# A change to a kernel

A Trainium2 kernel in raw Bass. Each change is traced through the code before it is run; then its result is given, and at the end why.

## The inputs

From the reference program:

~~~python
kernel_name = 'mk_recurrent_d2_jaxref_r4_2d5036'
~~~

The reference program's inputs, by name, type and shape:

~~~text
L0_attn_x: float32 [8, 1024, 256]
L0_attn_W: float32 [256, 768]
L0_ffn_gate_w: float32 [8, 256]
L0_ffn_wg: float32 [8, 256, 64]
L0_ffn_wu: float32 [8, 256, 64]
L0_ffn_wd: float32 [8, 64, 256]
L1_attn_W_qkv: float32 [256, 768]
L1_attn_W_out: float32 [256, 256]
L1_attn_b_out: float32 [256]
L1_ffn_attn_mask: bool [1024, 1024]
L1_ffn_Wg: float32 [256, 16]
L1_ffn_Wq: float32 [16, 256, 64]
L1_ffn_bq: float32 [16, 64]
L1_ffn_Wkv: float32 [16, 256, 128]
L1_ffn_bkv: float32 [16, 128]
L1_ffn_Wo: float32 [16, 64, 256]
L1_ffn_bo: float32 [256]
L1_ffn_ln_g: float32 [256]
L1_ffn_ln_b: float32 [256]
~~~

## The kernel

This version passes the check below. Parts that the changes do not touch are left out, as marked.

~~~python
from contextlib import ExitStack
import concourse.bass as bass
from concourse import mybir
F32 = mybir.dt.float32
F32R = mybir.dt.float32r
BF16 = mybir.dt.bfloat16
I32 = mybir.dt.int32
U32 = mybir.dt.uint32
ALU = mybir.AluOpType
ACT = mybir.ActivationFunctionType
AX_X = mybir.AxisListType.X
P = 128
# ... lines 13 to 30 left out
def program(nc, x, W, gate_w, wg, wu, wd, W_qkv, W_out, b_out, ln_g, ln_b, out):
    z = Names()
    z.B, z.L, z.D = x.shape
    z.E, _, z.DE = wg.shape
    z.KD = z.D // P
# ... lines 36 to 40 left out
    z.UT = 2
# ... lines 42 to 45 left out
    with ExitStack() as whole:
        z.whole = whole
        def sb(name, shape, dt=F32):
            return whole.enter_context(nc.sbuf_tensor(name, shape, dt))
        z.scattered, z.x_loaded = (
            [whole.enter_context(nc.semaphore(f"{name}{i}")) for i in range(count)]
            for name, count in (("scattered", 8), ("x_loaded", 4)))
        z.loaded = [[whole.enter_context(nc.semaphore(f"loaded{u}_{i}")) for i in range(4)] for u in range(2)]
        (z.q_full, z.kv_split, z.v_ready, z.zsum_ready, z.zinv_ready, z.rows_ready, z.index_ready,
         z.turned_ready, z.turned_copied, z.set_up) = (
            whole.enter_context(nc.semaphore(f"value_{name}")) for name in
            "q_full kv_split v_ready zsum_ready zinv_ready rows_ready index_ready turned_ready turned_copied set_up".split())
# ... lines 58 to 62 left out
        z.ident = sb("ident", [P, P])
        z.minus_one = sb("minus_one", [P, 1])
        z.ones_b = sb("ones_b", [P, P], BF16)
        z.before = sb("before", [P, P], BF16)
# ... lines 67 to 72 left out
        z.res = sb("res", [P, z.TILES, z.D])
# ... lines 74 to 81 left out
        first = first_layer(nc, z, W, gate_w, wg, wu, wd)
# ... lines 83 to 96 left out
        def _(sp):
            for stage in (first, moe, second):
                stage[0](sp)
        @block.tensor
        def _(pe):
# ... lines 102 to 104 left out
        def _(act):
# ... lines 106 to 108 left out
        def _(dve):
# ... lines 110 to 112 left out
        def _(pool):
            for stage in (first, moe, second):
                stage[4](pool)
def scope(nc, z, ctx, stage):
    def sb(name, shape, dt=F32):
        return ctx.enter_context(nc.sbuf_tensor(name, shape, dt))
    def ps(name, shape):
        return ctx.enter_context(nc.psum_tensor(name, shape, F32))
    def sems(names):
        return {n: z.whole.enter_context(nc.semaphore(f"{stage}_{n}")) for n in names.split()}
    return sb, ps, sems
def pipeline(eng, first, step, last, units, slots, tail=1):
    for n in range(first, slots):
        step(n, n % slots, n // slots)
    with eng.Fori(1, units // slots - tail) as r:
        for i in range(slots):
            step(r * slots + i, i, r)
    for n in range(units - tail * slots, last + 1):
        step(n, n % slots, n // slots)
# ... lines 132 to 135 left out
def parked(z, v):
    return z.res[:, z.UT * v:z.UT * v + z.UT, :].rearrange("p t d -> p (t d)").rearrange("p (k t) -> p k t", k=z.KD)
# ... lines 138 to 151 left out
def scale_values(nc, act, z, p, banks):
    act.wait_ge(z.zinv_ready, p + 1)
    for t in range(z.UT):
        nc.scalar.activation(z.res[:, z.UT * ORDER[p] + t, :], banks[:, t, 0:z.D], ACT.Copy,
# ... lines 156 to 159 left out
def first_layer(nc, z, W, gate_w, wg, wu, wd):
    KD, D, E, NK, NV = z.KD, z.D, z.E, z.NK, z.NV
    UT = z.UT
# ... lines 163 to 166 left out
    X_SLOTS, TWO = 4, 2
# ... lines 168 to 170 left out
    with ExitStack() as ctx:
        sb, ps, sems = scope(nc, z, ctx, "first")
# ... lines 173 to 177 left out
        w_s = sb("w_s", [P, KD, 3 * D])
# ... lines 179 to 197 left out
        xn = sb("xn", [P, SLOTS, UT, D])
        xn2 = sb("xn2", [P, TWO, 2, UT, D], F32R)
        xt2 = sb("xt2", [P, TWO, 2, KD, UT * P], F32R)
        kf = sb("kf", [P, TWO, UT, D])
        ones_s, tri_s, causal_s = (kf[:, 0].rearrange("p t d -> p (t d)")[:, k * P:(k + 1) * P] for k in range(3))
        gate_s = sb("gate_s", [E, D])
        gate_c = sb("gate_c", [E, D])
        k2 = sb("k2", [P, TWO, 2, UT, D], F32R)
        logit = sb("logit", [P, TWO, CT, E])
        best = sb("best", [P, TWO, CT])
        tied = sb("tied", [P, TWO, CT, E])
        lead = sb("lead", [P, TWO, CT])
        pick = sb("pick", [P, TWO, CT, E], BF16)
        row = sb("row", [P, TWO, CT, E])
        row_f = sb("row_f", [P, TWO, CT])
# ... lines 213 to 219 stand in the diff
        k_ps = ps("k1_ps", [P, UT, 512])
# ... lines 221 to 227 stand in the diff
                 "q_exp best_found ties_found ties_ranked lead_found picked counted "
                 "row_based row_masked row_found row_ready row_kept base_moved sums_done m_rounded m_split kv_ready "
                 "kv_rounded q_rounded q_split tables_made")
        w_loaded = [z.whole.enter_context(nc.semaphore(f"w_loaded{i}")) for i in range(3)]
        x_loaded = z.x_loaded
        scattered = z.scattered
        x_units = z.x.rearrange("b (n u p) d -> (b n) p u d", u=UT, p=P)
        def there(n, least=0):
            return not isinstance(n, int) or least <= n < UNITS
        at = lambda i, ahead: (i + ahead) % SLOTS
        CHUNKS = UNITS // CU
        def chunk_counted(n, i, r):
            c = CHUNKS - 2 if n == UNITS - 2 else CHUNKS - 1 if n == UNITS else None
            if n >= UNITS - 2:
                return None if c is None else (c, c % TWO, c % (SLOTS // CU))
            if (i - COUNT_LAG) % CU == 0 and there(n - COUNT_LAG):
                s = (i - COUNT_LAG) // CU
                return r * (SLOTS // CU) + s, s % TWO, s % (SLOTS // CU)
            return None
        def row_closed(n, i, r):
            if (i - 1) % ROW == 0 and there(n - ROW - 1):
                return r * TWO + (i - 1) // ROW - 1
            return None
        def run(eng, first, step, last):
            for n in range(first, last + 1):
                step(n, n % SLOTS, n // SLOTS)
        assert len(BESIDE_STEPS) == SPLIT
        value_of = {n: p for p, n in enumerate(BESIDE_STEPS)}.get
# ... lines 256 to 261 stand in the diff
        def kv_row(b, part):
            return kv2[:, bass.ds(b - SPLIT_ROWS[0], 1), part]
        weights = ((wq[:], w_s[:, :, 0:D]), (wkg[:, :, :, 0:D], w_s[:, :, D:2 * D]), (wkg[:, :, :, D:NK], gate_ps),
                   (wv[:, :, :, 0:D], w_s[:, :, 2 * D:3 * D]))
        def load_sorted(eng, u):
            eng.wait_ge(g["xn_ready"], UNITS)
            for i in range(SLOTS):
                eng.wait_ge(scattered[i], 16 * UT * UNITS // SLOTS)
            eng.wait_ge(g["tables_made"], 1)
            for i in range(X_SLOTS):
                load_tile(eng, z, i, i, u)
        z.first_sems, z.load_sorted = g, load_sorted
        def sync(sp):
            def load_weights(parts):
                for part in parts:
# ... lines 277 to 283 stand in the diff
                if there(m):
                    if there(m, X_SLOTS):
                        sp.wait_ge(g["xn_ready"], m - X_SLOTS + 1)
                    sp.dma_start(xa[:, at(i, 5) % X_SLOTS], x_units[m]).then_inc(x_loaded[at(i, 5) % X_SLOTS], 16)
                if isinstance(m, int) and m in (0, 1):
                    load_weights((0, 1) if m == 0 else (2,))
                if isinstance(m, int) and m == 4:
                    for k in range(KD):
                        for half, src in ((0, wg), (1, wu)):
                            sp.dma_start(z.wgu[:, k, :, half * z.DE:(half + 1) * z.DE],
                                         src[:, k * P:(k + 1) * P, :].rearrange("e p d -> p e d")).then_inc(g["moe_w_loaded"], 16)
                    for half in range(2):
                        sp.dma_start(z.wdn[half * z.DE:(half + 1) * z.DE], wd.rearrange("e d h -> d e h")).then_inc(g["moe_w_loaded"], 16)
                    sp.wait_ge(g["zeroed"], 1)
                    for e in range(E):
                        sp.dma_start(z.sorted_dram.ap()[e * z.REGION:e * z.REGION + P, :], zeros).then_inc(g["zeros_stored"], 16)
                if isinstance(m, int) and m == 8:
                    sp.wait_ge(g["split"], 4)
                    for half, src in ((0, wg), (1, wu)):
                        sp.dma_start(gu_end[:, :, half * z.DE:(half + 1) * z.DE], src[:, D - 1, :].partition_broadcast(P)).then_inc(g["moe_w_loaded"], 16)
            run(sp, -5, step, UNITS - 1)
            sp.wait_ge(g["zeros_stored"], 16 * E)
        def tensor(pe):
            def turn(n, i):
                if there(n):
# ... lines 309 to 311 left out
                    for k in range(KD):
                        for t in range(UT):
                            m = nc.tensor.transpose(t_ps[:, k, t * P:(t + 1) * P], xn[:, i, t, k * P:(k + 1) * P], z.ident[:])
                    m.then_inc(g["t_ready"], 1)
            def q(n, i, r):
                if there(n):
                    pe.wait_ge(g["t_split"], n + 1)
                    if there(n, 1):
                        pe.wait_ge(z.q_full, n)
                    for j in range(KD):
                        for k in range(KD):
                            m = mm3(nc, q_ps[:, j, :], [wq[:, a, k, j * P:(j + 1) * P] for a in range(2)],
                                    [xt2[:, i % TWO, a, k, :] for a in range(2)], j == 0 and k == 0, k == KD - 1, skip_group_check=True)
                    m.then_inc(g["q_ready"], 1)
            def keys(n, i, r):
                if there(n):
# ... lines 328 to 332 left out
                    for t in range(UT):
                        for k in range(KD):
                            m = mm3(nc, k_ps[:, t, 0:NK], [xt2[:, i % TWO, a, k, t * P:(t + 1) * P] for a in range(2)],
                                    [wkg[:, a, k, :] for a in range(2)], k == 0, k == KD - 1, skip_group_check=True)
                        if t == 0:
                            count(n, i, r)
                    m.then_inc(g["k_ready"], 1)
            def count(n, i, r):
                counted = chunk_counted(n, i, r)
                if counted:
                    c, s, _ = counted
# ... lines 344 to 350 left out
            def sums(n, i, r):
                if there(n):
# ... lines 353 to 357 left out
                    for t in range(UT):
                        st, en = first and t == 0, last and t == UT - 1
                        kk = [k2[:, i % TWO, a, t, :] for a in range(2)]
                        for j in range(KD):
                            m = mm3(nc, m_ps[:, j, 0:D], [xn2[:, i % TWO, a, t, j * P:(j + 1) * P] for a in range(2)], kk,
                                    st, en, skip_group_check=True)
                    m.then_inc(g["sums_done"], 1)
            def kv(n, i, r):
                b = row_closed(n, i, r)
                if b is not None:
                    if isinstance(b, int) and b == 0:
                        pe.wait_ge(g["split"], 4)
# ... lines 370 to 375 left out
                        for k in range(KD):
                            m = mm3(nc, kv_bank(b)[:, j, 0:NV], [m2[:, a, k, j * P:(j + 1) * P] for a in range(2)],
                                    [wv[:, a, k, :] for a in range(2)], k == 0, k == KD - 1, skip_group_check=True)
                    m.then_inc(g["kv_ready"], 1)
            def values(n):
                p = value_of(n)
                if p is not None:
                    banks = v_ps
                    pe.wait_ge(z.kv_split, (n - 1) // ROW)
                    pe.wait_ge(g["q_split"], p + 1)
                    if p:
                        pe.wait_ge(z.rows_ready, UT * p)
                    for t in range(UT):
                        for j in range(KD):
# ... lines 390 to 412 stand in the diff
            sums(UNITS - 1, SLOTS - 1, UNITS // SLOTS - 1)
            pe.wait_ge(z.q_full, UNITS)
            pe.wait_ge(g["t_split"], UNITS)
            whole_values(nc, pe, z, TAIL[1], tail_banks(TAIL[1]), SPLIT)
            pe.wait_ge(g["k_read"], UNITS)
            pe.wait_ge(g["base_moved"], CHUNKS)
            whole_values(nc, pe, z, TAIL[2], tail_banks(TAIL[2]), SPLIT)
            kv(UNITS + 1, 1, UNITS // SLOTS)
        def scalar(act):
            def norm_apply(n, i):
                if there(n):
                    act.wait_ge(g["shift_ready"], n + 1)
                    if there(n, SLOTS):
                        act.wait_ge(scattered[i], (n - i) * (16 * UT // SLOTS))
# ... lines 427 to 440 left out
            def exp_q(n, i):
                if there(n):
                    act.wait_ge(g["q_ready"], n + 1)
                    if isinstance(n, int) and n == UNITS - 1:
                        act.wait_ge(g["zeros_stored"], 16 * E)
                    nc.scalar.activation(z.res[:, bass.ds(UT * n, UT), :], tq_ps[:, 1].rearrange("p (t d) -> p t d", t=UT), ACT.Exp,
                                         bias=z.minus_one[:]).then_inc(g["q_exp"], 1)
            def exp_keys(n, i):
                if there(n):
# ... lines 450 to 452 left out
                    nc.scalar.activation(kf[:, i % TWO], k_ps[:, :, 0:D], ACT.Exp, bias=z.minus_one[:]).then_inc(g["k_exp"], 1)
            def round_keys(n, i):
                if there(n):
                    act.wait_ge(g["k_full"], n + 1)
                    if there(n, TWO):
                        act.wait_ge(g["sums_done"], n - TWO + 1)
                    nc.scalar.activation(k2[:, i % TWO, 0], kf[:, i % TWO], ACT.Copy).then_inc(g["k_rounded"], 1)
            def round_sums(n, i, r):
                if row_closed(n, i, r) is not None:
                    act.wait_ge(g["sums_done"], n - 1)
                    nc.scalar.activation(m2[:, 0], m_ps[:, :, 0:D], ACT.Copy).then_inc(g["m_rounded"], 1)
            def round_kv(n, i, r):
                b = row_closed(n, i, r)
                if b is not None:
# ... lines 467 to 470 left out
                    else:
                        nc.scalar.activation(kv_row(b, 0), bank.unsqueeze(1), ACT.Copy).then_inc(g["kv_rounded"], 1)
# ... lines 473 to 477 left out
                    act.wait_ge(z.q_full, ORDER[p] + 1)
                    if p >= Q_SLOTS:
                        act.wait_ge(z.v_ready, p - Q_SLOTS + 1)
                    nc.scalar.activation(qs[:, p % Q_SLOTS, 0], parked(z, ORDER[p]), ACT.Copy).then_inc(g["q_rounded"], 1)
            def round_weights(which):
                for k in which:
                    dst, src = weights[k]
                    if src is gate_ps:
                        act.wait_ge(g["gate_turned"], 1)
                    else:
                        act.wait_ge(g["centred"], min(k + 1, 3))
                    nc.scalar.activation(dst[:, 0], src, ACT.Copy).then_inc(g["rounded"], 1)
            def step(n, i, r):
                begin = isinstance(n, int) and n <= 0
# ... lines 492 to 512 stand in the diff
            round_kv(UNITS + 1, 1, UNITS // SLOTS)
            rows(TAIL[1])
            rows(TAIL[2])
        def vector(dve):
            def norm_stats(n, i):
                if there(n):
                    s = i % X_SLOTS
                    dve.wait_ge(x_loaded[s], (n - s) * (16 // X_SLOTS) + 16)
                    for t in range(UT):
                        nc.vector.bn_stats(stats[:, s, t], xa[:, s, t, :]).then_inc(g["stats_done"], 1)
            def stats_complete(n, i):
                if there(n):
                    dve.wait_ge(g["stats_done"], UT * n + UT)
            def find_moments(n, i):
# ... lines 527 to 539 left out
            def split_turned(n, i):
                if there(n):
                    dve.wait_ge(g["t_rounded"], n + 1)
                    nc.vector.tensor_tensor(xt2[:, i % TWO, 1], t_ps[:], xt2[:, i % TWO, 0].bitcast(F32), ALU.subtract).then_inc(g["t_split"], 1)
            def fill_q(n, i):
                if there(n):
                    f = z.res[:, bass.ds(UT * n, UT), :]
                    dve.wait_ge(g["q_exp"], n + 1)
                    nc.vector.scalar_tensor_tensor(f, f, 1.0, tq_ps[:, 1].rearrange("p (t d) -> p t d", t=UT), ALU.min, ALU.max).then_inc(z.q_full, 1)
            def fill_keys(n, i):
                if there(n):
                    f = kf[:, i % TWO]
                    dve.wait_ge(g["k_exp"], n + 1)
                    nc.vector.scalar_tensor_tensor(f, f, 1.0, k_ps[:, :, 0:D], ALU.min, ALU.max).then_inc(g["k_full"], 1)
                    nc.vector.tensor_copy(logit[:, i // CU % TWO, i % CU * UT:i % CU * UT + UT, :], k_ps[:, :, D:NK]).then_inc(g["k_read"], 1)
            def split_keys(n, i):
                if there(n):
                    dve.wait_ge(g["k_rounded"], n + 1)
                    nc.vector.tensor_tensor(k2[:, i % TWO, 1], kf[:, i % TWO], k2[:, i % TWO, 0].bitcast(F32), ALU.subtract).then_inc(g["k_split"], 1)
            def route_and_place(n, i, r):
                routed = (r * (SLOTS // CU) + i // CU + 1, i // CU % TWO) if there(n) and i % CU == CU - 1 else None
                counted = chunk_counted(n, i, r)
                if counted:
                    c, s, u = counted
                    dve.wait_ge(g["counted"], c + 1)
                    if not (isinstance(c, int) and c == 0):
                        dve.wait_ge(g["base_moved"], c)
                    nc.vector.tensor_tensor(row[:, s], count_ps[:, 0:CT * E].rearrange("p (t e) -> p t e", e=E),
                                            z.next_row[:].unsqueeze(1).to_broadcast([P, CT, E]), ALU.add).then_inc(g["row_based"], 1)
# ... lines 569 to 576 left out
                if routed:
                    dve.wait_ge(g["best_found"], rc)
                    nc.vector.tensor_tensor(tied[:, rs], logit[:, rs], best[:, rs].unsqueeze(2).to_broadcast([P, CT, E]), ALU.is_equal).then_inc(g["ties_found"], 1)
# ... lines 580 to 593 left out
                if routed:
                    dve.wait_ge(g["lead_found"], rc)
                    nc.vector.tensor_tensor(pick[:, rs], tied[:, rs], lead[:, rs].unsqueeze(2).to_broadcast([P, CT, E]), ALU.is_equal).then_inc(g["picked"], 1)
# ... lines 597 to 601 left out
            def split_sums(n, i, r):
                b = row_closed(n, i, r)
                if b is not None:
                    dve.wait_ge(g["m_rounded"], b + 1)
                    nc.vector.tensor_tensor(m2[:, 1], m_ps[:, :, 0:D], m2[:, 0].bitcast(F32), ALU.subtract).then_inc(g["m_split"], 1)
            def split_kv(n):
                b = row_closed(n, n % SLOTS, n // SLOTS)
                if b is not None and not whole(b):
                    dve.wait_ge(g["kv_rounded"], b)
                    nc.vector.tensor_tensor(kv_row(b, 1), kv_bank(b)[:, :, 0:NV].unsqueeze(1), kv_row(b, 0).bitcast(F32), ALU.subtract).then_inc(z.kv_split, 1)
            def divisors(p):
                if p is not None:
                    invert_sums(nc, dve, z, p, tail_banks(p))
            def split_next(p):
                if p is not None:
                    dve.wait_ge(g["q_rounded"], p + 1)
                    nc.vector.tensor_tensor(qs[:, p % Q_SLOTS, 1], parked(z, ORDER[p]), qs[:, p % Q_SLOTS, 0].bitcast(F32), ALU.subtract).then_inc(g["q_split"], 1)
            def centre_gate():
                dve.wait_ge(g["gate_loaded"], 16)
# ... lines 621 to 632 stand in the diff
            def split_weights(which):
                for k in which:
                    dst, src = weights[k]
                    dve.wait_ge(g["rounded"], k + 1)
                    nc.vector.tensor_tensor(dst[:, 1], src, dst[:, 0].bitcast(F32), ALU.subtract).then_inc(g["split"], 1)
            def sum_columns():
                nc.vector.tensor_scalar(wv[:, 1, :, D:NV], z.ident[:, 0:KD * (NV - D)].rearrange("p (k c) -> p k c", k=KD), 0.0, None, ALU.mult)
                nc.vector.tensor_scalar(wv[:, 0, 0:KD - 1, D:NV], z.ident[:, 0:(KD - 1) * (NV - D)].rearrange("p (k c) -> p k c", k=KD - 1), 0.0, None, ALU.mult)
                nc.vector.tensor_copy(wv[:, 0, KD - 1, D:NV], z.ident[:, P - 1:P].to_broadcast([P, NV - D]))
            def centre_experts(part):
                k, of = part // 2, slice(part % 2 * E // 2, (part % 2 + 1) * E // 2)
                dve.wait_ge(g["moe_w_loaded"], 16 * (2 * KD + 4))
                nc.vector.tensor_tensor(z.wgu[:, k, of], z.wgu[:, k, of], gu_end[:, of], ALU.subtract)
            links = 0
            def link(ins):
                nonlocal links
                links += 1
                ins.then_inc(g["step"], 1)
                dve.wait_ge(g["step"], links)
            shape = [P, z.SLOTS, E]
            of_slots = lambda v: v[:].unsqueeze(2).to_broadcast(shape)
            of_experts = lambda v: v[:].unsqueeze(1).to_broadcast(shape)
            spare = kf[:].rearrange("p s t d -> p (s t d)")
            past = spare[:, TWO * UT * D - z.SLOTS * E:TWO * UT * D].rearrange("p (s e) -> p s e", e=E)
            def table_experts():
                dve.wait_ge(g["base_moved"], CHUNKS)
                link(nc.vector.tensor_tensor(held[:], z.next_row[:], z.region0[:], ALU.subtract))
# ... lines 660 to 664 left out
            def table_owners():
                link(nc.vector.tensor_tensor(change[:, 0:E - 1], z.moved[:, 1:E], z.moved[:, 0:E - 1], ALU.subtract))
# ... lines 667 to 669 left out
                link(nc.vector.tensor_tensor(past, past, of_experts(change), ALU.mult))
                link(nc.vector.tensor_reduce(offset[:], past, AX_X, ALU.add))
            def table_rows():
                link(nc.vector.tensor_scalar(real[:], owner[:], float(E), None, ALU.is_lt))
                link(nc.vector.tensor_scalar(offset[:], offset[:], z.moved[:, 0:1], None, ALU.add))
                link(nc.vector.scalar_tensor_tensor(first_row[:], z.slot_id[:], float(P), offset[:], ALU.mult, ALU.add))
                link(nc.vector.tensor_tensor(first_row[:], first_row[:], real[:], ALU.mult))
                nc.vector.tensor_copy(z.row_i[:], first_row[:]).then_inc(g["tables_made"], 1)
            def table_names():
                link(nc.vector.tensor_scalar(owner[:], owner[:], float(E - 1), None, ALU.min))
                nc.vector.tensor_copy(z.owners_i[:], owner[:]).then_inc(g["tables_made"], 1)
            def step(n, i, r):
                ahead = n + 3, at(i, 3)
                begin = isinstance(n, int) and n <= 1
                if begin and n == -2:
# ... lines 685 to 712 stand in the diff
            nc.vector.memset(change[:, E - 1:E], 0.0)
            run(dve, -3, step, UNITS - 1)
            split_keys(UNITS - 1, SLOTS - 1)
            divisors(TAIL[0])
            route_and_place(UNITS, 0, UNITS // SLOTS)
            table_experts()
            split_sums(UNITS + 1, 1, UNITS // SLOTS)
# ... lines 720 to 725 stand in the diff
            dve.wait_ge(g["row_kept"], CHUNKS)
        def gpsimd(pool):
            def norm_scale(n, i):
                if there(n):
                    s = i % X_SLOTS
                    pool.wait_ge(g["var_ready"], n + 1)
                    nc.gpsimd.tensor_tensor(rstd[:, s], var_eps[:, s], z.neg_half[:, 0:UT], ALU.pow).then_inc(g["rstd_ready"], 1)
                    pool.wait_ge(g["rstd_ready"], n + 1)
                    nc.gpsimd.tensor_tensor(shift[:, s], neg_mean[:, s], rstd[:, s], ALU.mult).then_inc(g["shift_ready"], 1)
            def split_xn(n, i):
                if there(n):
                    pool.wait_ge(g["xn_rounded"], n + 1)
                    s = i % TWO
                    nc.gpsimd.tensor_tensor(xn2[:, s, 1], xn[:, i], xn2[:, s, 0].bitcast(F32), ALU.subtract).then_inc(g["xn_split"], 1)
            def placed(n, i, r):
                if there(n):
                    pool.wait_ge(g["row_ready"], r * (SLOTS // CU) + i // CU + 1)
            def scatter(n, i):
                if there(n):
                    for t in range(UT):
                        k = i % CU * UT + t
                        nc.gpsimd.indirect_dma_start(
                            out=z.sorted_dram.ap(), out_offset=bass.IndirectOffsetOnAxis(ap=row_u[:, i // CU, k:k + 1], axis=0),
                            in_=xn[:, i, t, :], in_offset=None).then_inc(scattered[i], 16)
            def placed_rows(n):
                placed(n, n % SLOTS, n // SLOTS)
# ... lines 752 to 758 stand in the diff
                if n >= UNITS - 2:
                    placed_rows(2 * n - UNITS - SCATTER_LAG + 2)
                    split_xn(n, i)
                    placed_rows(2 * n - UNITS - SCATTER_LAG + 3)
                else:
                    placed(n - SCATTER_LAG, at(i, -SCATTER_LAG), (n - SCATTER_LAG) // SLOTS)
                    split_xn(n, i)
                    scatter(n - SCATTER_LAG, at(i, -SCATTER_LAG))
            nc.gpsimd.memset(z.ident[:], 0.0).then_inc(g["blank"], 1)
            nc.gpsimd.memset(tri_s, 1.0).then_inc(g["blank"], 1)
            nc.gpsimd.memset(causal_s, 0.0).then_inc(g["blank"], 1)
            pool.wait_ge(g["blank"], 3)
            nc.gpsimd.affine_select(out=z.ident[:], in_=z.ident[:], compare_op=ALU.not_equal, fill=1.0, base=0,
                                    pattern=[[-1, P]], channel_multiplier=1).then_inc(g["consts"], 1)
            nc.gpsimd.affine_select(out=tri_s, in_=tri_s, compare_op=ALU.is_gt, fill=0.0, base=0,
                                    pattern=[[1, P]], channel_multiplier=-1).then_inc(g["consts"], 1)
            nc.gpsimd.affine_select(out=causal_s, in_=causal_s, compare_op=ALU.is_ge, fill=MASKED, base=0,
                                    pattern=[[-1, P]], channel_multiplier=1).then_inc(g["consts"], 1)
            nc.gpsimd.memset(ones_s, 1.0).then_inc(g["consts"], 1)
            nc.gpsimd.iota(ids[:], pattern=[[1, z.SLOTS]], base=0, channel_multiplier=0).then_inc(g["consts"], 1)
# ... lines 779 to 785 left out
            nc.gpsimd.memset(z.place[:, z.TILES:], 0.0).then_inc(g["consts"], 1)
            nc.gpsimd.memset(zeros, 0.0).then_inc(g["zeroed"], 1)
            pool.wait_ge(g["consts"], 6)
            run(pool, -2, step, UNITS - 1)
# ... lines 790 to 793 left out
def experts(nc, z, W_qkv, W_out, b_out, ln_g, ln_b):
    KD, D, E, DE, SLOTS = z.KD, z.D, z.E, z.DE, z.SLOTS
# ... lines 796 to 800 left out
    with ExitStack() as ctx:
        sb, ps, sems = scope(nc, z, ctx, "moe")
# ... lines 803 to 819 left out
        g = sems("weights_loaded shifts_ready shift_found t_ready t_copied gu_ready gate_relu squared hid_ready ht_ready ht_rounded ht_copied y_ready "
# ... lines 821 to 831 left out
        def sync(sp):
            def store(n, i):
                sp.wait_ge(g["silu_ready"], n + i + 1)
                sp.dma_start(y_rows[n + i], y[:, i]).then_inc(stored[i], 16)
            sp.wait_ge(z.first_sems["k_ready"], z.TILES // z.UT)
            for dst, src in ((z.w2, W_qkv), (z.wo, W_out)):
                sp.dma_start(dst[:], src.rearrange("(k p) n -> p k n", p=P)).then_inc(g["weights_loaded"], 16)
            sp.wait_ge(z.v_ready, SPLIT)
            sp.dma_start(w2_end[:], W_qkv[D - 1, :].partition_broadcast(P)).then_inc(g["weights_loaded"], 16)
            sp.wait_ge(z.first_sems["kv_ready"], len(SPLIT_ROWS) + len(WHOLE_ROWS))
            for dst, src in ((z.bout, b_out), (z.lng, ln_g), (z.lnb, ln_b)):
                sp.dma_start(dst[:], src.partition_broadcast(P)).then_inc(g["weights_loaded"], 16)
            z.load_sorted(sp, 0)
            load_second(sp, 0)
            with sp.Fori(0, ROUNDS - 2) as r:
                for i in range(QUAD + 1):
                    if i < QUAD:
                        load_again(sp, r * QUAD + 2 * QUAD, i, 0)
# ... lines 850 to 862 left out
        def tensor(pe):
            def turn(n, i, reused):
# ... lines 865 to 870 left out
                for k in range(KD):
                    for u in range(2):
                        t = nc.tensor.transpose(t_ps[:, i % 2, k, u, :], xg[:, i, u, k * P:(k + 1) * P], z.ident[:])
                t.then_inc(g["t_ready"], 1)
            def turn_weight(f):
# ... lines 876 to 883 left out
                for k in range(KD):
                    for j in range(KD):
                        t = nc.tensor.transpose(o[:, k, j * P:(j + 1) * P], src[:, j, k * P:(k + 1) * P], z.ident[:])
# ... lines 887 to 897 left out
            def turn_hidden(n, i, reused):
# ... lines 899 to 901 left out
                for u in range(2):
                    t = nc.tensor.transpose(ht_ps[:, i % 2, u * P:(u + 1) * P], hid[:, i % 2, u].rearrange("p c f -> p (c f)"), z.ident[:])
                t.then_inc(g["ht_ready"], 1)
            def down(n, i, e, reused):
# ... lines 906 to 908 left out
                for u in range(2):
                    for part in range(2):
                        m = nc.tensor.matmul(y_ps[:, i % 2, u, :], hidt[:, i % 2, u, :],
                                             wdn2[:, part, bass.ds(e[u], 1), :].rearrange("p a h -> p (a h)"),
                                             start=(u == 0 and part == 0), stop=(part == 1), skip_group_check=True)
                m.then_inc(g["y_ready"], 1)
            owners = [pe.alloc_register(f"owner{j}") for j in range(2 * QUAD)]
            earlier = {i: [pe.alloc_register(f"earlier{i}_{u}") for u in range(2)] for i in (2, 3)}
# ... lines 917 to 1043 left out
        def vector(dve):
            def hidden(n, i):
# ... lines 1046 to 1050 left out
                nc.vector.tensor_tensor(hid[:, i % 2], o[:, :, DE:2 * DE].unsqueeze(2).to_broadcast(twice),
                                        gate[:, i % 2].unsqueeze(2).to_broadcast(twice), ALU.mult).then_inc(g["hid_ready"], 1)
            def hidden_rest(n, i):
                dve.wait_ge(g["ht_rounded"], n + 1)
                nc.vector.tensor_tensor(hidt[DE:P, i % 2], ht_ps[DE:P, i % 2, 0:2 * P].rearrange("p (u t) -> p u t", u=2),
                                        hidt[DE:P, i % 2], ALU.subtract).then_inc(g["ht_copied"], 1)
# ... lines 1057 to 1081 left out
            def split_down(part):
                of = slice(part * E // 4, (part + 1) * E // 4)
                nc.vector.tensor_copy(wdn2[:, 0, of], z.wdn[:, of]).then_inc(g["wdn_rounded"], 1)
                dve.wait_ge(g["wdn_rounded"], part + 1)
                m = nc.vector.tensor_tensor(wdn2[:, 1, of], z.wdn[:, of], wdn2[:, 0, of], ALU.subtract)
                if part == 3:
# ... lines 1088 to 1099 left out
            nc.vector.tensor_tensor(shift_all[:], z.chosen[:], z.moved[:].unsqueeze(1).to_broadcast([P, z.TILES, E]), ALU.mult).then_inc(g["shifts_ready"], 1)
# ... lines 1101 to 1103 left out
            nc.vector.tensor_tensor(z.place[:, 0:z.TILES], z.place[:, 0:z.TILES], shift[:], ALU.subtract).then_inc(g["shift_found"], 1)
# ... lines 1105 to 1108 left out
            nc.vector.tensor_tensor(z.w2[:], z.w2[:], w2_end[:].unsqueeze(1).to_broadcast([P, KD, 3 * D]), ALU.subtract).then_inc(g["w2_centred"], 1)
            nc.vector.tensor_scalar(z.last_one[:], z.ident[:], z.ident[:, P - 1:P], None, ALU.mult).then_inc(z.set_up, 1)
# ... lines 1111 to 1118 left out
def second_layer(nc, z):
    B, KD, D = z.B, z.KD, z.D
    SCALE = float(D) ** -0.5
    assert D == 4 ** (D.bit_length() // 2)
    UT = 2
# ... lines 1124 to 1128 left out
    with ExitStack() as ctx:
        sb, ps, sems = scope(nc, z, ctx, "second")
# ... lines 1131 to 1155 left out
        v_ps = ps("v_ps", [P, UT, D])
# ... lines 1157 to 1163 left out
        g = sems("moe_scaled x_summed stats_done moments_ready var_ready rstd_ready shift_ready xn_ready t_ready t_copied q_ready q_copied "
# ... lines 1165 to 1174 left out
        tiles = lambda n: z.res[:, bass.ds(UT * n, UT), :]
        one_tile = lambda n, t: z.res[:, bass.ds(UT * n + t, 1), :]
        def there(n, least=0):
            return not isinstance(n, int) or least <= n < UNITS
        run = lambda eng, first, step, last: pipeline(eng, first, step, last, UNITS, TURN)
        at = lambda i, ahead: (i + ahead) % TURN
        turns = lambda n, i, k: (n - i % SLOTS) * (k // SLOTS)
        def sync(sp):
            def load(n, i):
                sp.dma_start(first_x(n), x_units[n]).then_inc(x_loaded[i % SLOTS], 16)
            def store(n, i):
                if there(n):
                    sp.wait_ge(g["out_ready"], n + 1)
                    sp.dma_start(out_units[n], att[:, i % SLOTS]).then_inc(out_stored[i % SLOTS], 16)
            def step(n, i, _):
# ... lines 1190 to 1192 left out
            sp.wait_ge(g["folded_ready"], 2)
            for n in range(SLOTS, DIRECT):
                sp.wait_ge(x_loaded[n % SLOTS], LOADED + 16)
                load(n, n)
            run(sp, 0, step, UNITS + 1)
            for i in range(SLOTS):
                sp.wait_ge(out_stored[i], 16 * UNITS // SLOTS)
        def tensor(pe):
            def q(n, i):
                if there(n):
                    pe.wait_ge(g["t_copied"], n + 1)
                    if there(n, 1):
                        pe.wait_ge(g["q_copied"], n)
                    for j in range(KD):
                        for k in range(KD):
                            m = nc.tensor.matmul(q_ps[:, j, :], wqk[:, k, j * P:(j + 1) * P], xt[:, i % 2, k, :],
                                                 start=(j == 0 and k == 0), stop=(k == KD - 1), skip_group_check=True)
                    m.then_inc(g["q_ready"], 1)
            def turn(n, i):
                if there(n):
# ... lines 1213 to 1215 left out
                    for k in range(KD):
                        rows = P if k < KD - 1 else P - 1
                        for t in range(UT):
                            m = nc.tensor.transpose(t_ps[0:rows, k, t * P:(t + 1) * P], xn[:, i % SLOTS, t, k * P:k * P + rows], z.ident[:])
                    m.then_inc(g["t_ready"], 1)
            def v(n, i):
                if there(n):
                    if there(n, 1):
                        pe.wait_ge(g["v_copied"], n)
                    for t in range(UT):
                        for k in range(KD):
                            m = nc.tensor.matmul(v_ps[:, t, :], xt[:, i % 2, k, t * P:(t + 1) * P], wvo[:, k, :],
                                                 start=(t == 0 and k == 0), stop=(k == KD - 1), skip_group_check=True)
                    m.then_inc(g["v_ready"], 1)
            def turn_probs(n, i):
                if there(n):
# ... lines 1232 to 1234 left out
                    for t in range(UT):
                        m = nc.tensor.transpose(pt_ps[:, t, :], pr[:, i % 2, t, :], z.ident[:])
# ... lines 1237 to 1255 left out
            def step(n, i, _):
# ... lines 1257 to 1264 left out
            def fold(f, o):
# ... lines 1266 to 1270 left out
                if o is v_ps:
# ... lines 1272 to 1274 left out
            def clear(o):
                return nc.tensor.matmul(o, z.ident_b[:], z.ones_b[:].unsqueeze(1).to_broadcast([P, 4, P]), start=True, stop=True, skip_group_check=True)
# ... lines 1277 to 1280 left out
            fold(1, v_ps)
# ... lines 1282 to 1294 left out
            run(pe, -1, step, UNITS)
        def scalar(act):
# ... lines 1297 to 1312 left out
            def copy_v(n, i):
                if there(n):
# ... lines 1315 to 1317 left out
                    nc.scalar.activation(vo[:, i % 2], v_ps[:], ACT.Copy).then_inc(g["v_copied"], 1)
            def norm_apply(n, i):
                if there(n):
                    act.wait_ge(g["shift_ready"], n + 1)
                    for t in range(UT):
                        m = nc.scalar.activation(xn[:, i % SLOTS, t, :].unsqueeze(1), one_tile(n, t), ACT.Identity,
# ... lines 1324 to 1335 left out
            def begin_scores(n, i):
                if there(n):
                    nc.scalar.activation(s_ps[i % 2][:, 0:UT], z.causal[:].unsqueeze(1).to_broadcast([P, UT, P]), ACT.Copy).then_inc(g["s_begun"], 1)
            def begin_attend(n, i):
                if there(n):
                    if there(n, 2):
                        act.wait_ge(g["gated"], n - 1)
                    nc.scalar.activation(a_ps[i % 2][:], z.eps_bias[:].unsqueeze(1).to_broadcast([P, UT, D]), ACT.Copy).then_inc(g["a_begun"], 1)
            def step(n, i, _):
# ... lines 1345 to 1360 left out
            copy_folded(1, wvo, v_ps)
            for p in END[1:6]:
                rows(p)
            step(-2, TURN - 2, 0)
# ... lines 1365 to 1368 left out
            run(act, -1, step, UNITS)
        def vector(dve):
# ... lines 1371 to 1381 left out
            def x1_complete(n, i):
                if isinstance(n, int) and n < DIRECT:
# ... lines 1384 to 1403 left out
            def centre_gate(n, i):
                if there(n):
                    dve.wait_ge(g["shift_ready"], n + 1)
                    for t in range(UT):
                        nc.vector.scalar_tensor_tensor(zg[:, i % SLOTS, t, :].unsqueeze(1), one_tile(n, t), neg_mean[:, i % SLOTS, t:t + 1], z.lng_half[:].unsqueeze(1),
# ... lines 1409 to 1454 left out
            def step(n, i, _):
                back, next_one, ahead = (n - 1, at(i, -1)), (n + 1, at(i, 1)), (n + 3, at(i, 3))
                normed = isinstance(n, int) and n + 3 < NORMED
# ... lines 1458 to 1476 left out
                if isinstance(n, int) and n == 2:
                    dve.wait_ge(z.rows_ready, UT * UNITS)
                if isinstance(n, int) and n + 6 < DIRECT:
# ... lines 1480 to 1490 left out
            step(-6, TURN - 6, 0)
            divisors(END[4])
            divisors(END[5])
            step(-5, TURN - 5, 0)
            divisors(END[6])
            divisors(END[7])
            run(dve, -4, step, UNITS + 1)
        def gpsimd(pool):
# ... lines 1499 to 1523 left out
            def step(n, i, _):
                first = isinstance(n, int) and n + 5 < NORMED
                normed = not first and isinstance(n, int) and n + 2 < NORMED
                direct = isinstance(n, int) and n + 5 < DIRECT
# ... lines 1528 to 1539 left out
            run(pool, -8, step, UNITS - 3)
# ... lines 1541 to 1558 left out
~~~

## The check

Each version is built for the chip and then run in the instruction-level simulator with its race detector on. The run must end, and the outputs must be finite and agree with the reference within bounds. A version can fail by a data race, a semaphore race, a deadlock, NaN or inf, wrong values, a read of memory that it has not written, or a refusal by the build. The simulator fills memory that was never written with NaN and refuses most reads of bytes that still belong to an earlier tile.

## Change 1, to the kernel above

~~~diff
--- before.py
+++ after.py
@@ -213,7 +213,7 @@
         row_u = sb("row_u", [P, SLOTS // CU, CT], U32)
         m2 = sb("m2", [P, 2, KD, D], F32R)
         gu_end = w_s[:].rearrange("p k n -> p (k n)")[:, 0:2 * E * z.DE].rearrange("p (e f) -> p e f", e=E)
-        row_end = z.res[:, 4 * UT:4 * UT + 3].rearrange("p t d -> p (t d)")
+        last_row = kf[:, 1].rearrange("p t d -> p (t d)")[:, 0:P]
         zeros = z.res[:, z.TILES - 1]
         tq_ps = ps("tq1_ps", [P, UT, 512])
         t_ps, q_ps = (tq_ps[:, i].rearrange("p (k t) -> p k t", k=KD) for i in range(2))
@@ -221,7 +221,7 @@
         m_ps = ps("m1_ps", [P, KD, 512])
         v_ps = ps("v1_ps", [P, UT, 512])
         count_ps = k_ps[:, 0, NK:NK + (CT + 1) * E]
-        g = sems("gate_loaded moe_w_loaded ends_loaded blank consts cast gate_centred gate_turned part_centred centred rounded split step "
+        g = sems("gate_loaded moe_w_loaded selector ends_spread blank consts cast gate_centred gate_turned part_centred centred rounded split step "
                  "zeroed zeros_stored "
                  "stats_done moments_ready var_ready rstd_ready shift_ready xn_ready xn_rounded "
                  "xn_split t_ready t_rounded t_split k_ready k_exp k_full k_read k_rounded k_split q_ready "
@@ -256,6 +256,7 @@
         tail_banks = lambda p: (v_ps, tq_ps, k_ps)[p - TAIL[0]] if p in TAIL else v_ps
         values_before = lambda n: sum(s < n for s in BESIDE_STEPS)
         gate_ps = v_ps[:, 0, 0:KD * E].rearrange("p (k e) -> p k e", e=E)
+        row_ends = (m_ps[:, 0, 0:D], m_ps[:, 1, 0:D], v_ps[:, 1, 0:D])
         kv_bank = lambda b: m_ps if b == UNITS // ROW - 1 else v_ps
         def whole(b):
             return isinstance(b, int) and b in WHOLE_ROWS
@@ -277,7 +278,6 @@
                     cols = slice(part * D, (part + 1) * D)
                     sp.dma_start(w_s[:, :, cols], W[:, cols].rearrange("(k p) n -> p k n", p=P)).then_inc(w_loaded[part], 16)
                     if part == 0:
-                        sp.dma_start(row_end, W[D - 1, :].partition_broadcast(P)).then_inc(g["ends_loaded"], 16)
                         sp.dma_start(gate_s[:], gate_w).then_inc(g["gate_loaded"], 16)
             def step(n, i, r):
                 m = n + 5
@@ -390,23 +390,38 @@
                             m = mm3(nc, banks[:, t, 0:NV], [qs[:, p % Q_SLOTS, a, j, t * P:(t + 1) * P] for a in range(2)],
                                     [kv2[:, ORDER[p] // ROW - SPLIT_ROWS[0], a, j, :] for a in range(2)], j == 0, j == KD - 1)
                     m.then_inc(z.v_ready, 1)
+            def spread_end(part):
+                pe.wait_ge(w_loaded[part], 16)
+                nc.tensor.matmul(row_ends[part], last_row, w_s[:, KD - 1, part * D:(part + 1) * D], start=True, stop=True).then_inc(g["ends_spread"], 1)
+            def stay_warm(count):
+                for _ in range(count):
+                    nc.tensor.matmul(k_ps[:, 0, 0:P], z.ident[:], z.ident[:], start=True, stop=True)
             def step(n, i, r):
+                begin = n == 0
+                if begin:
+                    stay_warm(2)
+                    spread_end(2)
+                    pe.wait_ge(g["split"], 1)
+                    q(n, i, r)
                 turn(n + 1, at(i, 1))
-                if isinstance(n, int) and n == 0:
-                    pe.wait_ge(g["split"], 1)
-                q(n, i, r)
-                if isinstance(n, int) and n == 0:
+                if not begin:
+                    q(n, i, r)
+                if begin:
                     pe.wait_ge(g["split"], 3)
                     pe.wait_ge(g["cast"], 5)
                 keys(n, i, r)
                 kv(n, i, r)
                 sums(n - 1, at(i, -1), r if i else r - 1)
                 values(n)
-            pe.wait_ge(g["consts"], 6)
+            pe.wait_ge(g["consts"], 1)
+            stay_warm(6)
+            pe.wait_ge(g["selector"], 1)
+            spread_end(0)
             pe.wait_ge(g["gate_centred"], 1)
             for k in range(KD):
                 t = nc.tensor.transpose(gate_ps[:, k], gate_c[:, k * P:(k + 1) * P], z.ident[0:E, 0:E])
             t.then_inc(g["gate_turned"], 1)
+            spread_end(1)
             run(pe, -1, step, UNITS - 1)
             whole_values(nc, pe, z, TAIL[0], tail_banks(TAIL[0]), SPLIT)
             count(UNITS, 0, 0)
@@ -492,21 +507,26 @@
                 round_sums(n, i, r)
                 if begin and n == -2:
                     norm_apply(0, 0)
-                    round_weights((0, 1, 2))
+                    round_weights((0,))
                 round_turned(n + 1, at(i, 1))
+                if begin:
+                    exp_q(n, i)
+                if begin and n == -1:
+                    round_weights((1, 2))
                 if begin and n > -2:
                     norm_apply(n + 2, at(i, 2))
                 round_xn(n, i)
                 rows(value_of(n - 1))
-                exp_q(n, i)
+                if not begin:
+                    exp_q(n, i)
                 if not begin:
                     norm_apply(n + 2, at(i, 2))
                 exp_keys(n, i)
                 round_kv(n, i, r)
                 round_next(value_of(n + 1))
-                round_keys(n, i)
                 if begin and n == 0:
                     round_weights((3,))
+                round_keys(n, i)
             run(act, -2, step, UNITS - 1)
             rows(TAIL[0])
             round_sums(UNITS + 1, 1, UNITS // SLOTS)
@@ -621,12 +641,10 @@
                 nc.vector.tensor_scalar(gate_c[:], gate_s[:], gate_s[:, D - 1:D], None, ALU.subtract).then_inc(g["gate_centred"], 1)
             def centre_weights(part):
                 cols = w_s[:, :, part * D:(part + 1) * D]
-                dve.wait_ge(w_loaded[part], 16)
-                dve.wait_ge(g["ends_loaded"], 16)
-                m = nc.vector.tensor_tensor(cols, cols, row_end[:, part * D:(part + 1) * D].unsqueeze(1).to_broadcast([P, KD, D]), ALU.subtract)
+                dve.wait_ge(g["ends_spread"], part + 1)
+                m = nc.vector.tensor_tensor(cols, cols, row_ends[part].unsqueeze(1).to_broadcast([P, KD, D]), ALU.subtract)
                 if part < 2:
                     m.then_inc(g["part_centred"], 1)
-                    dve.wait_ge(g["consts"], 6)
                     dve.wait_ge(g["part_centred"], part + 1)
                     m = nc.vector.tensor_scalar(cols[:, KD - 1, :], cols[:, KD - 1, :], z.ident[:, P - 1:P], None, ALU.add)
                 m.then_inc(g["centred"], 1)
@@ -685,28 +703,32 @@
                     centre_gate()
                     centre_weights(0)
                     centre_weights(1)
-                if begin and n == -1:
-                    split_weights((0, 1, 2))
+                    split_weights((0,))
+                if begin and n == 0:
                     centre_weights(2)
-                if begin and n == 1:
-                    sum_columns()
-                    split_weights((3,))
+                    fill_q(n, i)
                 split_keys(n - 1, at(i, -1))
                 split_kv(n - 1)
                 divisors(value_of(n - 1))
                 if there(n):
                     split_sums(n, i, r)
                 split_turned(n + 1, at(i, 1))
+                if begin and n == -1:
+                    split_weights((1, 2))
                 split_next(value_of(n))
                 norm_stats(*ahead)
                 stats_complete(*ahead)
-                fill_q(n, i)
+                if not (begin and n == 0):
+                    fill_q(n, i)
                 find_moments(*ahead)
                 negate_mean(*ahead)
                 variance_eps(*ahead)
                 fill_keys(n, i)
                 route_and_place(n, i, r)
                 keep_pick(n, i, r)
+                if n == 2:
+                    sum_columns()
+                    split_weights((3,))
                 if isinstance(n, int) and n >= UNITS - 8 and n % CU == 0:
                     centre_experts((n - UNITS + 8) // CU)
             nc.vector.memset(one_col[:], 1.0)
@@ -720,6 +742,8 @@
             table_owners()
             table_offsets()
             divisors(TAIL[1])
+            dve.wait_ge(g["consts"], 1)
+            nc.vector.tensor_copy(last_row, z.ident[:, P - 1:P].to_broadcast([P, P])).then_inc(g["selector"], 1)
             table_rows()
             divisors(TAIL[2])
             table_names()
@@ -752,7 +776,7 @@
                 scatter(n, n % SLOTS)
             def step(n, i, r):
                 norm_scale(n + 2, at(i, 2))
-                if isinstance(n, int) and n == -1:
+                if isinstance(n, int) and n == -2:
                     for dst, src in ((z.ones_b, ones_s), (z.before, tri_s), (z.causal, causal_s),
                                      (z.ident_b, z.ident[:]), (z.slot_id, ids[:])):
                         nc.gpsimd.tensor_copy(dst[:], src).then_inc(g["cast"], 1)
~~~

### Trace

1. Hunks in the diff's order.
 - Buffers: `row_end` (a view of `z.res`) goes; `last_row = kf[:, 1]...[:, 0:P]` comes, F32 [128,128].
 - Semaphores: `ends_loaded` goes; `selector` and `ends_spread` come.
 - `row_ends` names banks `m_ps[:,0]`, `m_ps[:,1]`, `v_ps[:,1]`, columns 0:D.
 - SP: the broadcast DMA of W's last row goes.
 - TensorE: `spread_end`, `stay_warm`; the consts wait falls from 6 to 1; a wait on `selector`; `spread_end(0)`, `(1)` before the loop and `(2)` at n == 0; q moves ahead of the turn at n == 0.
 - ScalarE: weight rounding and `exp_q` move.
 - VectorE: `centre_weights` waits on `ends_spread` and reads PSUM; the consts-6 wait goes; splits, centring and `fill_q` move.
 - VectorE, third hunk: the copy that fills `last_row` is added between `divisors(TAIL[1])` and `table_rows()`.
 - GpSimd: the casts move from n == -1 to n == -2.

2. New names: who creates the contents of `last_row`? The only writer is `nc.vector.tensor_copy(last_row, z.ident[:, P - 1:P].to_broadcast([P, P])).then_inc(g["selector"], 1)`. Row p of it is ident[p, 127] in every column, so as a stationary operand it picks contraction row 127 and spreads it to all 128 output partitions. With `w_s[:, KD - 1, cols]` as the moving operand, row 127 is W[D-1, cols]. The arithmetic is right: a sum of one value times 1.0 and zeros. `last_row` starts in `kf[:, 1]`, while `ones_s`, `tri_s`, `causal_s` sit in `kf[:, 0]`, so they do not overlap.

3. Are the operands legal? The matmul reads SBUF and writes one PSUM bank each: `m_ps` is [P, KD, 512] F32, one 2 KiB bank per KD index, and `v_ps[:,1]` is one bank. The subtraction in `centre_weights` has one SBUF and one PSUM input, within the Trainium skill's PSUM limit of one PSUM tensor input for a VectorE instruction. This closes.

4. The consts wait of 1 on TensorE. `consts` is incremented by the `affine_select` on `z.ident` first, then by five or more further instructions, all on GpSimd. Can a later one meet the wait before ident is complete? The Trainium skill's GPSIMD page says a core begins the next instruction only after its own share of the last, and an instruction completes when all eight cores are done. So any later completion implies that the ident one is done. `stay_warm(6)` then reads `z.ident` written, and writes `k_ps[:, 0, 0:P]`, whose first VectorE or ScalarE reader is at n = 0. This closes for the prologue.

5. TensorE prologue by hand. Order: `wait_ge(consts, 1)`; six matmuls; `wait_ge(selector, 1)`; `spread_end(0)`, which waits `w_loaded[0] >= 16` and increments `ends_spread` to 1; `wait_ge(gate_centred, 1)`; two transposes and `gate_turned`; `spread_end(1)` takes `ends_spread` to 2. In step n = 0, `spread_end(2)` takes it to 3. So `ends_spread >= 1` is impossible until `selector` is 1.

6. Where does VectorE raise `selector`? Question: is the copy before the loop, as the TensorE prologue needs? The hunk header places it at old line 720, with context `table_owners()`, `table_offsets()`, `divisors(TAIL[1])` above and `table_rows()`, `divisors(TAIL[2])`, `table_names()` below. The printed order in `vector` is:
 - `nc.vector.memset(change[:, E - 1:E], 0.0)`
 - `run(dve, -3, step, UNITS - 1)`
 - `split_keys(UNITS - 1, ...)`, `divisors(TAIL[0])`, `route_and_place(UNITS, ...)`, `table_experts()`, `split_sums(UNITS + 1, ...)`
 - the hunk's lines.
 So the copy is issued after all of `run`. It is not inside a function called earlier: the `def`s of the tables end before `def step`, and the neighbours are calls at the level of `run`.

7. VectorE inside `run`. Trip n = -3: `begin` holds, the n == -2 block is skipped; `norm_stats(0, ...)` and the moments for unit 0 run. Trip n = -2: `centre_gate()` waits `gate_loaded >= 16`, which SP's DMA supplies, and raises `gate_centred`. Then `centre_weights(0)`: `dve.wait_ge(g["ends_spread"], part + 1)`, so `ends_spread >= 1`. By step 5 TensorE increments it only after `selector >= 1`, and by step 6 `selector` is raised only further on in VectorE's own stream. VectorE waits on TensorE, and TensorE waits on VectorE.

8. Can anything else increment either semaphore? Both names are new in this diff, so the unchanged left-out lines cannot raise them by name. In the diff `ends_spread` is raised only in `spread_end`, and `selector` only by that copy. A wait on the engine's queue holds the instructions behind it, so VectorE cannot reach the copy past the blocked subtraction. The cycle closes with no timing involved.

9. Does something fail before it? Up to the block the other engines do this: SP loads x and W. In step -5 `there(0)` gives `load_weights((0, 1))`, and unit 1 gives part 2. Loads of units 4 and later wait on `xn_ready`. GpSimd builds the constants, passes `consts >= 6`, enters n = -2, `norm_scale(0)` waits `var_ready >= 1`, met by VectorE's trip -3 through the chain there, then casts out of `kf[:, 0]` and `ids`. Their sources were completed by the wait of 6, and nobody has yet written kf. `split_xn(-2)` is off, since `there(-2)` is false. `norm_scale(1)` waits `var_ready >= 2`, from VectorE's blocked trip -2.

10. ScalarE: at n = -2 `norm_apply(0, 0)` proceeds once `shift_ready` is 1, then `round_weights((0,))` waits `centred >= 1`, which comes after the blocked subtraction. It stops there. No memory is shared unordered among these, and no bank is touched by two engines: only TensorE has written `k_ps`.

11. Remaining places, had the copy come first. `centre_weights(2)` at VectorE n = 0 reads `v_ps[:,1]` after `ends_spread >= 3`, TensorE having issued it at its own n = 0 before its wait on `split >= 1`, so no new cycle there. `split_weights((3,))` at n == 2 follows `centred` 3. ScalarE's `round_weights((3,))` at n = 0 waits `gate_turned` or `centred` values already supplied. `gate_ps` in `v_ps[:,0]` is a different bank from `v_ps[:,1]`. These do not affect the first failure.

12. Weighing. The certain fault on every schedule is the two-engine cycle: TensorE at `pe.wait_ge(g["selector"], 1)` and VectorE at `dve.wait_ge(g["ends_spread"], 1)`, with the only `selector` increment queued after VectorE's whole loop. ScalarE, GpSimd and SP then stall behind them. No earlier race, unwritten read or build refusal was found. The forecast is a deadlock.

Verdict before the run: it deadlocks (chance of passing: 2 in 100).

### Result

The version deadlocked.

~~~text
DeadlockException: Deadlock detected!
simulate(): machine quiescent with 41 timeline(s) still parked — deadlock:
  core 0 I-4489: parked on SemWait { wait: SyncWait { sync_type: semaphore, id: 140, ant_name: Some("first_centred"), wait_mode: sem_ge_imm, wait_value: Some(1), wait_reg: None }, receive_overhead_ns: 8 }
  core 0 I-557: parked on SemWait { wait: SyncWait { sync_type: semaphore, id: 132, ant_name: Some("first_selector"), wait_mode: sem_ge_imm, wait_value: Some(1), wait_reg: None }, receive_overhead_ns: 12 }
  core 0 I-6058: parked on SemWait { wait: SyncWait { sync_type: semaphore, id: 133, ant_name: Some("first_ends_spread"), wait_mode: sem_ge_imm, wait_value: Some(1), wait_reg: None }, receive_overhead_ns: 7 }
[cut]
~~~

## Trying a fix

Step 7 found this cycle: I-557's `first_selector` >= 1 is TensorE's wait, I-6058's `first_ends_spread` >= 1 is VectorE's, and I-4489's `first_centred` >= 1 is ScalarE's stall behind them. The message is cut. The selector copy belongs before VectorE's `run`.

~~~diff
--- before.py
+++ after.py
@@ -734,4 +734,6 @@
             nc.vector.memset(one_col[:], 1.0)
             nc.vector.memset(change[:, E - 1:E], 0.0)
+            dve.wait_ge(g["consts"], 1)
+            nc.vector.tensor_copy(last_row, z.ident[:, P - 1:P].to_broadcast([P, P])).then_inc(g["selector"], 1)
             run(dve, -3, step, UNITS - 1)
             split_keys(UNITS - 1, SLOTS - 1)
@@ -743,6 +745,4 @@
             table_offsets()
             divisors(TAIL[1])
-            dve.wait_ge(g["consts"], 1)
-            nc.vector.tensor_copy(last_row, z.ident[:, P - 1:P].to_broadcast([P, P])).then_inc(g["selector"], 1)
             table_rows()
             divisors(TAIL[2])
~~~

The copy now needs only GpSimd's first `consts` increment, so `selector` rises before VectorE waits on `ends_spread`. The same wait also covers VectorE's later reads of `z.ident`. `kf[:, 1]` is next written by `exp_keys(1)`, behind `k_ready` >= 2 and so behind `spread_end(2)`. The reordered steps show no second cycle; the remaining risk is a race in left-out waits or in the early `consts` count. Chance of passing: 90 in 100.

The patched version passed the check.

The run confirms that raising `selector` before VectorE's `run` cures the deadlock in the simulator (the patched version was not run on a chip). It keeps the whole change and moves only the wait and copy. Trip -3's statistics now queue behind `consts` 1. By the printed order the start of trip -2, before `centre_weights(0)`, would also serve (not run). The forecast's `k_ready` >= 2 for `exp_keys(1)` rests on left-out lines.

## Why change 1 failed

The deciding rule is that a wait holds the later instructions of its own stream, so the wait can never be met if it depends, directly or through another engine, on an increment queued behind it. Before the change, SP's DMA raised `ends_loaded` without waiting for VectorE.

A chip would hang too (not run): the Trainium skill's page on debugging hangs names an unsatisfiable set of semaphore waits as a cause.

The trace in hindsight. The forecast was right, by the real cause: steps 5 to 7 decided it, and step 8 ruled out another source of the increments.

Step 9 is false in "nobody has yet written kf": GpSimd itself had written `tri_s`, `causal_s` and `ones_s` in `kf[:, 0]`; no other printed instruction had overwritten them.

Step 11 is false in "waits `gate_turned` or `centred` values already supplied": for k = 3 the wait is `centred` 3, raised by `centre_weights(2)` only in VectorE's trip 0.

The result bears out step 10's stop at `centred` 1. The patched version settles, for the simulator, that no further cycle or race stands in the reordered prologue. Step 9's chain to `var_ready` rested partly on left-out lines.

To carry over. When a change adds a semaphore wait, find the increments that it needs in their own engines' issue order, and check that no wait ahead of them depends on the result, directly or through another engine. Here the increment came from a copy queued after `run`, and the loop needed it in its trip -2.
